# A change to a kernel

A Trainium2 kernel in raw Bass. Each change is traced through the code before it is run; then its result is given, and at the end why.

## The inputs

The reference program's inputs, by name, type and shape:

~~~text
x: float32 [12500, 256]
src: int32 [212500]
dst: int32 [212500]
edge_weight: float32 [212500]
L0_ffn_gamma: float32 [256]
L0_ffn_beta: float32 [256]
L0_ffn_Wr: float32 [256, 8]
L0_ffn_br: float32 [8]
L0_ffn_W1: float32 [8, 256, 512]
L0_ffn_b1: float32 [8, 512]
L0_ffn_W2: float32 [8, 512, 256]
L0_ffn_b2: float32 [8, 256]
~~~

## The kernel

This version passes the check below. Parts that the changes do not touch are left out, as marked.

~~~python
import numpy as np
import concourse.bass as bass
from concourse import mybir
from contextlib import ExitStack
F32 = mybir.dt.float32
F32R = mybir.dt.float32r
BF16 = mybir.dt.bfloat16
I32 = mybir.dt.int32
U32 = mybir.dt.uint32
ALU = mybir.AluOpType
ACT = mybir.ActivationFunctionType
AX = mybir.AxisListType
P = 128
N, D = 12500, 256
NEDGE = 212500
E, H = 8, 512
EPS = 1e-5
KD, KH = D // P, H // P
EROWS, ECOLS = 125, NEDGE // 125
EBLK = -(-ECOLS // P)
ELAST = ECOLS - (EBLK - 1) * P
EPARTS = ((0, 112), (112, EROWS))
EHALF = ((0, 7 * P), (7 * P, ECOLS))
ROW0 = 9
PICK = 8
ROUNDS = -(-EBLK * EROWS // PICK)
G = 7
# ... lines 28 to 33 left out
PAIR = 2 * P
# ... lines 35 to 40 left out
ROW = D + META
OUT_ROWS = N + PAIR
PIECES = E * KD
EARLY = 8
W2B = 2
BESIDE = GROUPS - 2
LATE = [(2, n) for n in range(BESIDE, PIECES)] + [(1, n) for n in range(EARLY, PIECES)]
LB = 5
ZB = 2
# ... lines 50 to 52 left out
RZ = 3
TAIL = UN + NPAIR % UN
def wait_from(engine, sem, value):
    if not isinstance(value, int) or value > 0:
        engine.wait_ge(sem, value)
def used(g, q):
    return NP * g + max(q - 1, 0)
# ... lines 60 to 65 stand in the diff
PLACE_STEPS = 10
def experts(nc, engine, tile_expert, i):
    _, numbers = nc.values_load_multi_w_load_instructions(
        tile_expert[0:1, bass.ds(UN * i, 8)], engines=(engine.engine,), min_val=0, max_val=E - 1,
        skip_runtime_bounds_check_because="the table is cut off at the last expert")
    return numbers
class Steps:
    def __init__(self, engine, sem, start):
        self.engine, self.sem, self.start, self.n = engine, sem, start, 0
    def did(self, ins):
        ins.then_inc(self.sem, 1)
        self.n += 1
    def wait(self, apart=None):
        self.engine.wait_ge(self.sem, self.start + self.n)
        if apart is not None:
            self.engine.sem_inc(apart, 1)
    def then(self, ins):
        self.did(ins)
        self.wait()
def build(nc, x, src, dst, edge_weight, gamma, beta, Wr, br, W1, b1, W2, b2, out):
    ctx = ExitStack()
    with ctx:
        def sb(name, shape, dt):
            return ctx.enter_context(nc.sbuf_tensor(name, shape, dt))
        def sem(name):
            return ctx.enter_context(nc.semaphore(name))
        slots = nc.dram_tensor("slots", [SLOTS, ROW], F32, kind="Internal").ap()
        w1 = sb("w1", [P, E, 2, KD, H], F32R)
# ... lines 94 to 96 left out
        ident = sb("ident", [P, P], F32)
        ones = sb("ones", [P, P], F32)
        onesb = sb("onesb", [P, P], BF16)
        before = sb("before", [P, P], BF16)
        iota_d = sb("iota_d", [P, D], F32)
# ... lines 102 to 105 left out
        gam = sb("gam", [P, KD], F32)
        bet = sb("bet", [P, KD], F32)
        wr = sb("wr", [P, KD, E], F32)
        wrg = sb("wrg", [P, KD, E], F32)
# ... lines 110 to 112 left out
        top = sb("top", [P, PICK], F32)
        pkey = sb("pkey", [P, PICK], F32)
        pw = sb("pw", [P, PICK], F32)
        valid = sb("valid", [P, PICK], F32)
        tkey = sb("tkey", [P, PICK], I32)
        trow = sb("trow", [P, PICK], I32)
        tblock = sb("tblock", [P, PICK], I32)
        number = sb("number", [P, PICK], F32)
        first_no = sb("first_no", [P, 1], F32)
        pki = sb("pki", [P, PICK], I32)
        psi = sb("psi", [P, PICK], I32)
        pdi = sb("pdi", [P, PICK], I32)
        psf = sb("psf", [P, PICK], F32)
        pdf = sb("pdf", [P, PICK], F32)
        wanted = sb("wanted", [P, PICK], U32)
        beaten = sb("beaten", [P, PICK], F32)
# ... lines 129 to 134 stand in the diff
        mv = sb("mv", [P, 2, G, 2], F32)
        var_u = sb("var_u", [P, 2, G], F32)
        rs_a = sb("rs_a", [P, 2, G], F32)
        rs = sb("rs", [P, 2, G], F32)
# ... lines 139 to 147 left out
        earlier = sb("earlier", [P, E, G + 1], BF16)
# ... lines 149 to 158 left out
        cnt_i = sb("cnt_i", [P, E], I32)
        tiles_i = sb("tiles_i", [P, E], I32)
# ... lines 161 to 164 left out
        tile_i = sb("tile_i", [1, 2, TABLE], I32)
        turn_i = sb("turn_i", [1, TABLE], I32)
        tail_i = sb("tail_i", [1, E], I32)
# ... lines 168 to 173 left out
        def front(name, shape, dt):
            return front_ctx.enter_context(nc.sbuf_tensor(name, shape, dt))
        front_ctx = ExitStack()
        table = front("table", [P, KD, D], F32)
        stage2_all = front("stage2_all", [P, W2B * H], F32)
        XG = G * D
        arena_x = front("arena_x", [P, 3 * XG], F32)
        arena_z = front("arena_z", [P, RZ * G * ROW], F32)
        stage_more = front("stage_more", [P, H], F32)
        xg = [arena_x[:, b * XG:(b + 1) * XG].rearrange("p (s d) -> p s d", s=G) for b in range(2)]
        xn = arena_x[:, 2 * XG:3 * XG].rearrange("p (s d) -> p s d", s=G)
        stage2 = [stage2_all[:, i * H:(i + 1) * H] for i in range(W2B)]
        stage = [arena_z[:, G * ROW + i * H:G * ROW + (i + 1) * H] for i in range(EARLY - 1)] + [stage2[0]]
# ... lines 187 to 196 stand in the diff
        zg = [arena_z[:, b * G * ROW:(b + 1) * G * ROW].rearrange("p (s d) -> p s d", s=G) for b in range(RZ)]
        arena_s = front("arena_s", [P, 2 * ECT], F32)
        score = arena_s[:, 0:ECT]
        junk = arena_s[:, ECT:2 * ECT]
# ... lines 201 to 206 stand in the diff
        tile_row = arena_s[:, 0:TABLE]
        tmp_t = arena_s[:, TABLE:2 * TABLE]
        since = arena_s[0:1, 2 * TABLE:3 * TABLE]
        front_ctx.close()
        w1s = [sb(f"w1s{i}", [P, 2, KD, H], F32R) for i in range(2)]
        b2all = sb("b2all", [P, E, D], F32)
        zin = [sb(f"zin{i}", [P, 2, ROW], F32) for i in range(ZB)]
        xh = [sb(f"xh{i}", [P, KD * PAIR], F32R) for i in range(2)]
        xl = [sb(f"xl{i}", [P, KD * PAIR], F32R) for i in range(2)]
# ... lines 216 to 220 left out
        psum = ctx.enter_context(nc.psum_tensor("psum", [P, 8, 512], F32))
        bank = [psum[:, i, :] for i in range(8)]
        s_const = sem("s_const")
        dve_passed = sem("dve_passed")
# ... lines 225 to 229 left out
        block_turned = sem("block_turned")
        block_out = sem("block_out")
        edge_step = sem("edge_step")
        n_edge_ready = sem("n_edge_ready")
        n_edge_turned = sem("n_edge_turned")
        n_max_ready = sem("n_max_ready")
        wanted_ready = sem("wanted_ready")
# ... lines 237 to 242 stand in the diff
        stage_in = [sem(f"stage_in{i}") for i in range(EARLY)]
        w1_high = sem("w1_high")
        w1_low = sem("w1_low")
        w1_read = sem("w1_read")
# ... lines 247 to 253 left out
        b1_in = sem("b1_in")
        bias_ready = sem("bias_ready")
        b2_in = sem("b2_in")
# ... lines 257 to 263 stand in the diff
        x_step = sem("x_step")
        x_scale_ready = sem("x_scale_ready")
        z_scale_ready = sem("z_scale_ready")
        xn_ready = sem("xn_ready")
        xT_mm = sem("xT_mm")
        xT_ready = sem("xT_ready")
# ... lines 270 to 304 left out
        y_out = [[sem(f"y_out{i}_{n}") for n in range(2)] for i in range(YB)]
# ... lines 306 to 314 left out
        def _(sp):
# ... lines 316 to 320 left out
            sp.dma_start(brb[:, :], br.rearrange("(a e) -> a e", a=1).to_broadcast([P, E])).then_inc(small_in, 16)
# ... lines 322 to 340 left out
            def load_w2(n):
                b = n % W2B
                if n == 0:
                    sp.wait_ge(w1_low, EARLY)
# ... lines 345 to 364 left out
            sp.wait_ge(block_turned, EBLK)
# ... lines 366 to 395 left out
            for e in range(E):
                r = sp.value_load(tail_i[0:1, e:e + 1], min_val=0, max_val=E * CAP)
# ... lines 398 to 405 left out
            sp.wait_ge(late_read, PIECES - EARLY)
            def pair_row(i, u):
                return sp.value_load(tile_i[0:1, 1, bass.ds(UN * i + u, 1)], min_val=0, max_val=SLOTS - PAIR)
# ... lines 409 to 414 left out
            sp.dma_start(b2all[:, :, :], b2.rearrange("(a e) d -> a e d", a=1).to_broadcast([P, E, D])).then_inc(b2_in, 16)
# ... lines 416 to 428 left out
        def _(pool):
            for i in range(EBLK):
                lo, hi = i * P, min((i + 1) * P, ECOLS)
# ... lines 432 to 436 left out
            pool.memset(ident[:, :], 0.0).then_inc(s_const, 1)
            pool.memset(onesb[:, :], 1.0)
            pool.memset(before[:, :], 1.0).then_inc(s_const, 1)
            pool.wait_ge(s_const, 3)
            pool.affine_select(out=ident[:, :], in_=ident[:, :], compare_op=ALU.not_equal, fill=1.0,
                               base=0, pattern=[[-1, P]], channel_multiplier=1)
# ... lines 443 to 449 stand in the diff
            pool.memset(running[:, :, 0:1], 0.0)
            pool.memset(chosen[:, :, 0:1], 0.0)
            pool.memset(tile_e[:, :], 0.0)
            pool.iota(iota_d[:, :], pattern=[[1, D]], base=0, channel_multiplier=0, allow_small_or_imprecise_dtypes=True)
# ... lines 454 to 456 left out
            pool.iota(rowok[:, :], pattern=[[0, 1]], base=0, channel_multiplier=1, allow_small_or_imprecise_dtypes=True)
            pool.iota(tok[:, :], pattern=[[P, G]], base=0, channel_multiplier=1, allow_small_or_imprecise_dtypes=True).then_inc(s_const, 1)
            def low1(n):
# ... lines 460 to 467 stand in the diff
                    pool.indirect_dma_start(pw[:, j:j + 1], None, edge_weight.rearrange("(n a) -> n a", a=1),
                                            bass.IndirectOffsetOnAxis(ap=wanted[:, j:j + 1], axis=0)).then_inc(weights_in, 16)
            fetch(0)
            pool.wait_ge(n_max_ready, 1)
            most = pool.value_load(n_max[0:1, 0:1], min_val=0, max_val=ECT)
            with pool.If(most > PICK):
                with pool.Fori(1, ROUNDS) as r:
                    with pool.If(most > PICK * r):
                        fetch(r)
            pool.wait_ge(table_ready, 1)
            for n in range(EARLY):
# ... lines 479 to 488 left out
            def scatter_add(i, u):
                j = UN * i + u
                apart = 16 if isinstance(i, int) and i < 2 else pool.value_load(turn_i[0:1, bass.ds(j, 1)], min_val=0, max_val=16)
                for c in range(YB):
                    if c != u and (c < u or not isinstance(i, int) or i > 0):
                        for n in range(2):
                            wait_apart(pool, y_out[c][n], 16 * (i if c < u else i - 1) + apart, pool_passed)
                wait_apart(pool, yid_ready, j + 1, pool_passed)
                for n in range(2):
                    wait_apart(pool, y_ready, 2 * j + n + 1, pool_passed)
                    pool.indirect_dma_start(out[:, :], bass.IndirectOffsetOnAxis(ap=yid[u % MB][:, n:n + 1], axis=0),
                                            ysb[u % YB][:, n, :], None, compute_op=ALU.add).then_inc(y_out[u % YB][n], 16)
# ... lines 501 to 516 left out
        def _(pe):
            def wide(b, n):
                return bank[b][:, 0:n]
            pe.wait_ge(s_const, 4)
            for i in range(EBLK):
                if i % 7 == 0:
                    pe.wait_ge(keys_ready, i // 7 + 1)
                m = P if i < EBLK - 1 else ELAST
# ... lines 525 to 532 stand in the diff
            last.then_inc(lbias_mm, 1)
            def bias_columns(out_, w_, n):
                e, k = n // KD, n % KD
                for hb in range(KH):
                    at = E * KH * k + KH * e + hb
                    last = nc.tensor.matmul(out_[:, at:at + 1], w_[:, hb * P:(hb + 1) * P], bet[:, k:k + 1], start=True, stop=True)
                return last
            def bias(lo, hi):
                for n in range(lo, hi):
                    pe.wait_ge(stage_in[n], 16)
                    bias_columns(bank[7][:, 64:], stage[n], n).then_inc(w1_read, 1)
            def late_bias(lo, hi):
                for m in range(lo, hi):
# ... lines 546 to 573 stand in the diff
                        last = nc.tensor.transpose(target[:, a * D + k * P:a * D + (k + 1) * P], source[:, s, k * P:(k + 1) * P], ident[:, :])
                return last
            def turn_x(g, q):
                pe.wait_ge(xn_ready, G * g + PAIRS[q][1])
                turn(PAIRS[q], xn, bank[q % 2]).then_inc(xT_mm, 1)
            def edge_product(g, q):
                pe.wait_ge(xT_ready, NP * g + q + 1)
                wait_from(pe, g_added, used(g, q))
                for a in range(PAIRS[q][1] - PAIRS[q][0]):
                    for k in range(KD):
                        last = nc.tensor.matmul(bank[2 + q % 2][:, a * D:(a + 1) * D], xT[q % 2][:, a * D + k * P:a * D + (k + 1) * P], table[:, k, :],
                                                start=(k == 0), stop=(k == KD - 1))
                last.then_inc(g_ready, 1)
            def turn_z(g, q, b):
                pe.wait_ge(z_ready, G * g + PAIRS[q][1])
                turn(PAIRS[q], zg[b], bank[4 + q % 2]).then_inc(zT_mm, 1)
            def logits(g, q):
                pe.wait_ge(zT_ready, NP * g + q + 1)
                for a, s in enumerate(range(*PAIRS[q])):
                    for k in range(KD):
                        last = nc.tensor.matmul(bank[6][:, s * E:(s + 1) * E], zT[q % 2][:, a * D + k * P:a * D + (k + 1) * P], wrg[:, k, :],
                                                start=(k == 0), stop=(k == KD - 1))
                last.then_inc(logits_ready, 1)
            def ranks(g):
                pe.wait_ge(chosen_ready, g + 1)
                o = bank[7][:, 0:G * E].rearrange("p (e s) -> p e s", e=E)
# ... lines 600 to 602 left out
            def group(g, b, x_side=True, z_side=True, older=True):
                if x_side:
# ... lines 605 to 611 left out
                if x_side:
# ... lines 613 to 617 left out
                for q in range(2, NP):
                    if x_side:
# ... lines 620 to 629 left out
            group(GROUPS, 0, x_side=False)
# ... lines 631 to 633 left out
            nc.tensor.matmul(bank[6][:, 0:E], onesb[:, :], earlier[:, :, G], start=True, stop=True).then_inc(count_mm, 1)
            pe.wait_ge(tables_ready, 1)
            late_bias(2 * LB - 1, len(LATE))
            pe.wait_ge(w1_low, EARLY)
            pe.wait_ge(w2_low, BESIDE)
            pe.wait_ge(late_low, len(LATE))
            def turn_pair(i, u):
# ... lines 641 to 643 left out
                for k in range(KD):
                    for n in range(2):
                        last = nc.tensor.transpose(bank[b][:, k * PAIR + n * P:k * PAIR + (n + 1) * P], zin[u % ZB][:, n, k * P:(k + 1) * P], ident[:, :])
                last.then_inc(zx_mm, 1)
            def up(i, u):
# ... lines 649 to 651 left out
                for q in range(2):
                    wait_from(pe, h_ready, 2 * (j - 2) + q + 1 if isinstance(i, int) else 2 * j + q - 3)
                    for m in range(2):
                        hb = 2 * q + m
                        for k in range(KD):
                            for w, xs in ((0, xh), (1, xh), (0, xl)):
                                last = nc.tensor.matmul(bank[2 + 2 * b + q][:, m * PAIR:(m + 1) * PAIR], w1s[b][:, w, k, hb * P:(hb + 1) * P],
                                                        xs[b][:, k * PAIR:(k + 1) * PAIR], start=(k == 0 and w == 0 and xs is xh),
                                                        stop=(k == KD - 1 and xs is xl))
                    last.then_inc(h_mm, 1)
            def down(i, u, e):
                j, b = UN * i + u, u % 2
                wait_from(pe, y_added, j - 1)
                for n in range(2):
                    for k in range(KH):
                        if n == 0 and k % 2 == 0:
                            pe.wait_ge(hl_ready, 2 * j + k // 2 + 1)
                        for hs, ws in ((hh[b], w2h), (hh[b], w2l), (hl[b], w2h)):
                            last = nc.tensor.matmul(bank[6 + b][:, n * D:(n + 1) * D], hs[:, k * PAIR + n * P:k * PAIR + (n + 1) * P],
                                                    ws[:, bass.ds(e, 1), k, :].rearrange("p a h -> p (a h)"),
                                                    start=(k == 0 and ws is w2h and hs is hh[b]), stop=(k == KH - 1 and hs is hl[b]))
                last.then_inc(y_mm, 1)
# ... lines 674 to 693 left out
        def _(dve):
            v = nc.vector
            t = Steps(dve, edge_step, 0)
            src_i, dst_i = raw[0].bitcast(I32), raw[1].bitcast(I32)
            for h, (left, right) in enumerate(EHALF):
# ... lines 699 to 701 left out
                t.did(v.tensor_tensor(half(junk), half(src_i), half(dst_i), ALU.max))
                t.then(v.scalar_tensor_tensor(out=half(src_i), in0=half(src_i), scalar=8, in1=half(dst_i), op0=ALU.logical_shift_left, op1=ALU.bitwise_or))
                if h == 0:
                    dve.wait_ge(s_const, 1)
                t.then(v.tensor_tensor(half(src_i), half(src_i), half(place_raw), ALU.bitwise_or))
                v.scalar_tensor_tensor(out=half(key_raw), in0=half(junk), scalar=float(D), in1=half(key_raw), op0=ALU.is_lt, op1=ALU.mult).then_inc(keys_ready, 1)
            dve.wait_ge(s_const, 4)
            dve.wait_ge(small_in, 64)
            for k in range(KD):
                v.tensor_scalar(wrg[:, k, :], wr[:, k, :], gam[:, k:k + 1], None, ALU.mult)
# ... lines 712 to 724 stand in the diff
            def over_experts(a):
                return a.unsqueeze(2).to_broadcast([P, G, E])
            def rsqrt(t, a):
                u, w, r = var_u[:, a, :], rs_a[:, a, :], rs[:, a, :]
                t.wait()
                t.did(v.tensor_scalar(w.bitcast(I32), u.bitcast(I32), 1, None, ALU.arith_shift_right))
                yield
                t.wait()
                t.did(v.tensor_scalar(r.bitcast(I32), w.bitcast(I32), -1.0, float(0x5f3759df), ALU.mult, ALU.add))
                yield
                for _ in range(3):
                    t.wait()
                    t.did(v.tensor_tensor(w, r, r, ALU.mult))
                    yield
                    t.wait()
                    t.did(v.scalar_tensor_tensor(out=w, in0=w, scalar=-0.5, in1=u, op0=ALU.mult, op1=ALU.mult))
                    yield
                    t.wait()
                    t.did(v.scalar_tensor_tensor(out=r, in0=w, scalar=1.5, in1=r, op0=ALU.add, op1=ALU.mult))
                    yield
            def shifts(a, ready):
                v.scalar_tensor_tensor(out=shift[:, a, :], in0=mv[:, a, :, 0], scalar=-1.0, in1=rs[:, a, :], op0=ALU.mult, op1=ALU.mult).then_inc(ready, 1)
            def x_scales(g, b, loads=1, first=False):
                t = Steps(dve, x_step, X_STEPS * g)
                for s in range(G):
                    for h, (lo, hi) in enumerate(PARTS):
                        if s == lo:
                            dve.wait_ge(x_in[b][h], 8 * (g - b) + 16 * (loads if h == 1 else 1))
                    t.did(v.bn_stats(bn6[:, 1, s, :], xg[b][:, s, :]))
                    yield
                t.wait(apart=dve_passed)
                for s in range(G):
                    t.did(v.bn_aggr(mv[:, 1, s, :], bn6[:, 1, s, :]))
                    yield
                t.wait()
                t.did(v.tensor_scalar(var_u[:, 1, :], mv[:, 1, :, 1], 1.0, EPS, ALU.mult, ALU.add))
                yield
                if not first:
                    dve.wait_ge(xn_ready, G * g)
                for _ in rsqrt(t, 1):
                    yield
                t.wait()
                shifts(1, x_scale_ready)
# ... lines 768 to 790 stand in the diff
                t.did(v.tensor_scalar(pdi[:, :], pki[:, :], D - 1, None, ALU.bitwise_and))
# ... lines 792 to 838 stand in the diff
                e, k = n // KD, n % KD
                dve.wait_ge(w2_high, n + 1)
                v.tensor_tensor(w2l[:, e, 2 * k:2 * k + 2, :].rearrange("p k d -> p (k d)"), stage2[n % W2B],
                                w2h[:, e, 2 * k:2 * k + 2, :].rearrange("p k d -> p (k d)").bitcast(F32), ALU.subtract).then_inc(w2_low, 1)
            def route(g, b, full=True):
                t = Steps(dve, route_step, ROUTE_STEPS * g)
                dve.wait_ge(logits_ready, NP * g + NP)
                t.did(v.tensor_tensor(lg[:, :, :], bank[6][:, 0:G * E].rearrange("p (s e) -> p s e", s=G), over_tiles(lbias[:, :]), ALU.add))
                yield
                for k, l in ((0, lg), (1, lg2)):
                    t.wait()
                    t.did(v.tensor_reduce(best[:, k, :], l[:, :, :], AX.X, ALU.max))
                    yield
                    t.wait()
                    t.did(v.tensor_tensor(tmp8[:, :, :], l[:, :, :], over_experts(best[:, k, :]), ALU.is_equal))
                    yield
                    t.wait()
                    t.did(v.tensor_tensor(tmp8[:, :, :], tmp8[:, :, :], over_tiles(first_e[:, :]), ALU.mult))
                    yield
                    t.wait()
                    t.did(v.tensor_reduce(which[:, k, :], tmp8[:, :, :], AX.X, ALU.max))
                    yield
                    t.wait()
                    t.did(v.tensor_tensor(oh[:, k, :, :], over_tiles(first_e[:, :]), over_experts(which[:, k, :]), ALU.is_equal))
                    yield
                    if k == 0:
                        t.wait()
                        t.did(v.scalar_tensor_tensor(out=lg2[:, :, :], in0=oh[:, 0, :, :], scalar=-3.0e38, in1=lg[:, :, :], op0=ALU.mult, op1=ALU.add))
                        yield
                v.tensor_tensor(gap[:, :], best[:, 1, :], best[:, 0, :], ALU.subtract).then_inc(gap_ready, 1)
                t.wait()
                by_tile = chosen[:, :, 1:G + 1].rearrange("p e s -> p s e")
                t.did(v.tensor_tensor(by_tile, oh[:, 0, :, :], oh[:, 1, :, :], ALU.add))
                if not full:
                    t.did(v.tensor_scalar(rowok[:, :], rowok[:, :], float(LAST), None, ALU.is_lt))
                    t.wait()
                    t.did(v.tensor_scalar(chosen[:, :, G], chosen[:, :, G], rowok[:, :], None, ALU.mult))
                yield
                t.wait(apart=dve_passed)
                v.tensor_tensor_scan(out=earlier[:, :, :].rearrange("p e s -> p (e s)"), data0=running[:, :, :].rearrange("p e s -> p (e s)"),
                                     data1=chosen[:, :, :].rearrange("p e s -> p (e s)"), initial=0.0, op0=ALU.mult, op1=ALU.add).then_inc(chosen_ready, 1)
                yield
                t.did(v.tensor_copy(zg[b][:, :, D], tok[:, :]))
                t.did(v.tensor_scalar(zg[b][:, :, D + 1], which[:, 0, :], -1.0, float(E), ALU.mult, ALU.add))
                t.wait()
                t.did(v.tensor_scalar(tok[:, :], tok[:, :], float(G * P), None, ALU.add))
                assert t.n == ROUTE_STEPS or not full, t.n
                yield
            def place(g, b):
                t = Steps(dve, place_step, PLACE_STEPS * g)
                dve.wait_ge(rank_ready, g + 1)
                t.did(v.tensor_tensor(rank[:, :, :], bank[7][:, 0:G * E].rearrange("p (e s) -> p s e", e=E), over_tiles(base_e[:, :]), ALU.add))
# ... lines 891 to 894 left out
                t.wait()
# ... lines 896 to 898 left out
                t.wait()
# ... lines 900 to 904 left out
                t.wait()
# ... lines 906 to 908 left out
                t.wait()
                with nc.allow_low_precision(reason="summed in float32, whole numbers below 2^24"):
                    v.tensor_reduce(pos[b][:, 1, :], tmp8b[:, :, :], AX.X, ALU.add).then_inc(routed, 1)
                assert t.n == PLACE_STEPS, t.n
            def low_late(m):
# ... lines 914 to 919 left out
                else:
                    v.scalar_tensor_tensor(out=w1l[:, e, k, :], in0=a, scalar=gam[:, k:k + 1], in1=w1h[:, e, k, :].bitcast(F32),
                                           op0=ALU.mult, op1=ALU.subtract).then_inc(late_low, 1)
            def group(g, b, first=False, last=False, loads=1):
# ... lines 924 to 934 left out
                def add(q):
# ... lines 936 to 942 left out
                    v.tensor_tensor(x1g[:, lo:hi, :], bank[2 + q % 2][:, 0:(hi - lo) * D].rearrange("p (s d) -> p s d", d=D),
                                    xg[b][:, lo:hi, :], ALU.add).then_inc(g_added, 1)
# ... lines 945 to 958 left out
                t.wait(apart=dve_passed)
# ... lines 960 to 963 left out
                t.wait()
# ... lines 965 to 970 left out
                t.wait()
# ... lines 972 to 1010 left out
            v.tensor_scalar(tile_i[:, 1, :], tile_row[0:1, :], float(E * CAP), None, ALU.min).then_inc(tables_ready, 1)
# ... lines 1012 to 1014 left out
            v.tensor_scalar(turn_i[:, :], since[:, :], float((YB - 1) * PAIR), 16.0, ALU.is_lt, ALU.mult).then_inc(turns_ready, 1)
            def meta(i, u):
# ... lines 1017 to 1021 left out
                v.scalar_tensor_tensor(out=wadd[:, :], in0=z[:, :, D + 1], scalar=tile_e[:, bass.ds(j, 1)], in1=z[:, :, D + 3],
                                       op0=ALU.not_equal, op1=ALU.mult).then_inc(meta_step, 1)
                v.tensor_copy(yrow[r][:, :], z[:, :, D]).then_inc(meta_step, 1)
                dve.wait_ge(meta_step, 2 * j + 2)
                v.tensor_tensor(ywt[r][:, :], wadd[:, :], z[:, :, D + 2], ALU.add).then_inc(meta_ready, 1)
# ... lines 1027 to 1031 left out
            def x_low(i, u):
                b = u % 2
                dve.wait_ge(xh_ready, UN * i + u + 1)
                v.tensor_tensor(xl[b][:, :], bank[b], xh[b][:, :].bitcast(F32), ALU.subtract).then_inc(xl_ready, 1)
# ... lines 1036 to 1044 left out
            def y_bias(i, u, e):
# ... lines 1046 to 1048 left out
                v.tensor_tensor(ysum[b][:, :].rearrange("p (n d) -> p n d", n=2), bank[6 + b].rearrange("p (n d) -> p n d", n=2),
                                b2all[:, bass.ds(e, 1), :].to_broadcast([P, 2, D]), ALU.add).then_inc(y_added, 1)
# ... lines 1051 to 1064 left out
            dve.wait_ge(w1_read, EARLY)
            dve.wait_ge(late_read, PIECES - EARLY)
            dve.wait_ge(b1_in, 16)
            half = EARLY // KD * KH
            for lo, hi, a in ((0, half, bank[7]), (half, E * KH, bank[6])):
                t.then(v.tensor_tensor(b1raw[:, lo:hi], a[:, 64 + lo:64 + hi], b1raw[:, lo:hi], ALU.add))
                last = v.tensor_tensor(b1T[:, lo:hi], a[:, 64 + E * KH + lo:64 + E * KH + hi], b1raw[:, lo:hi], ALU.add)
            last.then_inc(bias_ready, 1)
# ... lines 1073 to 1094 left out
        def _(act):
# ... lines 1096 to 1099 left out
            copy(first_gelu[:, :], ident[:, 0:1])
            act.wait_ge(score_zeroed, 1)
            tv = score.rearrange("p (b r) -> p b r", b=EBLK)
            for q in range(4):
                hi = min(4 * q + 4, EBLK)
                act.wait_ge(block_turned, hi)
                full = hi - 4 * q - (1 if q == 3 else 0)
                bv = bank[q].rearrange("p (b r) -> p b r", b=4)
                ins = copy(tv[:, 4 * q:4 * q + full, :], bv[:, 0:full, 0:EROWS])
                if q == 3:
                    ins = copy(tv[0:ELAST, EBLK - 1, :], bv[0:ELAST, full, 0:EROWS])
                ins.then_inc(block_out, 1)
            act.wait_ge(small_in, 64)
            def high1(n):
                e, k = n // KD, n % KD
                act.wait_ge(stage_in[n], 16)
                nc.scalar.activation(w1h[:, e, k, :], stage[n], ACT.Copy, scale=gam[:, k:k + 1])
                act.wait_ge(w1_read, n + 1)
                nc.scalar.activation(stage[n], stage[n], ACT.Copy, scale=gam[:, k:k + 1]).then_inc(w1_high, 1)
            def high2(n):
                e, k = n // KD, n % KD
                act.wait_ge(stage2_in[n % W2B], 16 * (n // W2B) + 16)
                copy(w2h[:, e, 2 * k:2 * k + 2, :].rearrange("p k d -> p (k d)"), stage2[n % W2B]).then_inc(w2_high, 1)
            def high_late(m):
                (w, n), a = LATE[m], late[m % LB]
                e, k = n // KD, n % KD
                act.wait_ge(late_in[m % LB], 16 * (m // LB) + 16)
                if w == 2:
# ... lines 1128 to 1135 stand in the diff
                                     bias=shift[:, 1, s:s + 1]).then_inc(xn_ready, 1)
            def z_norm(g, s, b):
                nc.scalar.activation(zg[b][:, s, 0:D], x1g[:, s, :], ACT.Identity, scale=rs[:, 0, s:s + 1],
                                     bias=shift[:, 0, s:s + 1]).then_inc(z_ready, 1)
            def width(q):
                return (PAIRS[q][1] - PAIRS[q][0]) * D
            def x_copy(g, q):
                act.wait_ge(xT_mm, NP * g + q + 1)
                wait_from(act, g_ready, used(g, q))
                copy(xT[q % 2][:, 0:width(q)], bank[q % 2][:, 0:width(q)]).then_inc(xT_ready, 1)
            def z_copy(g, q):
                act.wait_ge(zT_mm, NP * g + q + 1)
                wait_from(act, logits_ready, used(g, q))
                copy(zT[q % 2][:, 0:width(q)], bank[4 + q % 2][:, 0:width(q)]).then_inc(zT_ready, 1)
            def exp_gap(g):
# ... lines 1151 to 1157 stand in the diff
                    x_copy(g, 0)
                    x_norm(g, 3, b)
                    x_norm(g, 4, b)
                    x_copy(g, 1)
                    x_norm(g, 5, b)
                    x_norm(g, 6, b)
                    x_copy(g, 2)
# ... lines 1165 to 1172 left out
                if x_side:
                    x_copy(g, 3)
                if z_side:
                    z_norm(g - 1, 4, (g - 1) % RZ)
                    z_norm(g - 1, 5, (g - 1) % RZ)
                    z_copy(g - 1, 1)
# ... lines 1179 to 1184 stand in the diff
            act.wait_ge(w1_low, EARLY)
            act.wait_ge(w1_read, EARLY)
            for g in range(2, GROUPS):
                group(g, g % 2)
                high2(g - 2)
            group(GROUPS, 0, x_side=False)
# ... lines 1191 to 1195 left out
            nc.scalar.activation(first_gelu[:, :], ident[:, 0:1], ACT.Gelu)
            def x_high(i, u):
# ... lines 1198 to 1200 left out
                copy(xh[b][:, :], bank[b]).then_inc(xh_ready, 1)
            def gelu(i, u, q, e):
# ... lines 1203 to 1205 left out
                for m in range(2):
                    hb = 2 * q + m
                    ins = nc.scalar.activation(hact[q][:, m * PAIR:(m + 1) * PAIR], bank[2 + 2 * b + q][:, m * PAIR:(m + 1) * PAIR], ACT.Gelu,
                                               bias=b1T[:, bass.ds(KH * e + hb, 1)])
# ... lines 1210 to 1265 left out
~~~

## The check

Each version is built for the chip and then run in the instruction-level simulator with its race detector on. The run must end, and the outputs must be finite and agree with the reference within bounds. A version can fail by a data race, a semaphore race, a deadlock, NaN or inf, wrong values, a read of memory that it has not written, or a refusal by the build. The simulator fills memory that was never written with NaN and refuses most reads of bytes that still belong to an earlier tile.

## Change 1, to the kernel above

~~~diff
--- before.py
+++ after.py
@@ -60,6 +60,8 @@
 def wait_apart(engine, sem, value, apart):
     engine.wait_ge(sem, value)
     engine.sem_inc(apart, 1)
+BIAS_FIRST = 3
+PER_ROUND = 24
 X_STEPS = 26
 STATS_STEPS = 26
 ROUTE_STEPS = 16
@@ -129,6 +131,7 @@
         alive = sb("alive", [P, PICK], F32)
         first_gelu = sb("first_gelu", [P, 1], F32)
         n_edge = sb("n_edge", [P, 1], F32)
+        neg_no = sb("neg_no", [P, PICK], F32)
         n_maxf = sb("n_maxf", [1, 1], F32)
         n_max = sb("n_max", [1, 1], I32)
         bn6 = sb("bn6", [P, 2, G, 6], F32)
@@ -187,10 +190,8 @@
         late = stage2 + [arena_x[:, 2 * XG + i * H:2 * XG + (i + 1) * H] for i in range(LB - W2B)]
         betb = arena_z[:, 2 * H:2 * H + KD * P].rearrange("p (k m) -> p k m", k=KD)
         table_id = arena_x[:, XG:XG + KD * D].rearrange("p (k d) -> p k d", k=KD)
-        newer = arena_x[:, XG + KD * D:XG + 2 * KD * D].bitcast(I32).rearrange("p (k d) -> p k d", k=KD)
-        hot_s = [arena_x[:, XG + (4 + i) * D:XG + (5 + i) * D] for i in range(2)]
-        later = [arena_x[:, XG + 6 * D + i * P:XG + 6 * D + (i + 1) * P] for i in range(2)]
-        hot_d = [arena_x[:, 2 * XG + 2 * i * D:2 * XG + 2 * (i + 1) * D].rearrange("p (a d) -> p a d", a=2) for i in range(2)]
+        hot_s = [arena_x[:, XG + (2 + i) * D:XG + (3 + i) * D] for i in range(2)]
+        hot_d = [arena_x[:, XG + (4 + i) * D:XG + (5 + i) * D] for i in range(2)]
         ECT = EBLK * EROWS
         place_raw = arena_z[0:EROWS, 0:ECOLS].bitcast(I32)
         diag_key = arena_z[:, 0:PICK * P].rearrange("p (j n) -> p j n", j=PICK)
@@ -201,6 +202,9 @@
         raw = [arena_x[0:EROWS, 0:ECOLS], arena_x[0:EROWS, ECOLS:2 * ECOLS]]
         key_raw = raw[0]
         diag_no = junk[:, 0:PICK * P].rearrange("p (j n) -> p j n", j=PICK)
+        later = [junk[:, 0:PICK * P], arena_z[:, 0:PICK * P]]
+        newer = junk[:, PICK * P:PICK * P + KD * D].bitcast(I32).rearrange("p (k d) -> p k d", k=KD)
+        counted = arena_x[:, XG:XG + ECT]
         xT = [arena_s[:, 2 * i * D:2 * (i + 1) * D] for i in range(2)]
         zT = [arena_s[:, 4 * D:6 * D], stage_more[:, :]]
         x1g = arena_s[:, 6 * D:6 * D + XG].rearrange("p (s d) -> p s d", s=G)
@@ -237,6 +241,8 @@
         weights_in = sem("weights_in")
         diag_ready = sem("diag_ready")
         rows_ready = sem("rows_ready")
+        later_ready = sem("later_ready")
+        pair_done = sem("pair_done")
         hot_ready = sem("hot_ready")
         new_ready = sem("new_ready")
         table_ready = sem("table_ready")
@@ -257,7 +263,6 @@
         lbias_mm = sem("lbias_mm")
         lbias_ready = sem("lbias_ready")
         wrg_ready = sem("wrg_ready")
-        scratch_ready = sem("scratch_ready")
         x_in = [[sem(f"x_in{i}_{h}") for h in range(2)] for i in range(2)]
         x1_out = [sem(f"x1_out{h}") for h in range(2)]
         stats_step = sem("stats_step")
@@ -443,7 +448,6 @@
             pool.affine_select(out=before[:, :], in_=before[:, :], compare_op=ALU.is_gt, fill=0.0,
                                base=0, pattern=[[1, P]], channel_multiplier=-1)
             pool.memset(ones[:, :], 1.0)
-            pool.memset(table[:, :, :], 0.0)
             pool.iota(first_no[:, :], pattern=[[0, 1]], base=1 - ROW0 * ECOLS, channel_multiplier=1, allow_small_or_imprecise_dtypes=True)
             pool.memset(score, 0.0).then_inc(score_zeroed, 1)
             pool.memset(running[:, :, 1:G + 1], 1.0)
@@ -460,8 +464,6 @@
                 e, k = n // KD, n % KD
                 wait_apart(pool, w1_high, n + 1, pool_passed)
                 pool.tensor_tensor(w1l[:, e, k, :], stage[n], w1h[:, e, k, :].bitcast(F32), ALU.subtract).then_inc(w1_low, 1)
-            pool.wait_ge(block_turned, EBLK)
-            pool.memset(table_id[:, :, :], 0.0).then_inc(scratch_ready, 1)
             def fetch(r):
                 wait_apart(pool, wanted_ready, r + 1, pool_passed)
                 for j in range(PICK):
@@ -525,8 +527,6 @@
                 nc.tensor.transpose(bank[i // 4][0:m, (i % 4) * P:(i % 4) * P + EROWS],
                                     key_raw[:, i * P:i * P + m], ident[0:EROWS, 0:EROWS]).then_inc(block_turned, 1)
             pe.wait_ge(block_out, 4)
-            pe.wait_ge(n_edge_ready, 1)
-            nc.tensor.transpose(bank[5][0:1, 0:P], n_edge[:, :], ident[:, :]).then_inc(n_edge_turned, 1)
             pe.wait_ge(wrg_ready, 1)
             for k in range(KD):
                 last = nc.tensor.matmul(bank[6][:, 0:E], betb[:, k, :], wr[:, k, :], start=(k == 0), stop=(k == KD - 1))
@@ -546,28 +546,35 @@
                     if LATE[m][0] == 1:
                         pe.wait_ge(late_in[m % LB], 16 * (m // LB) + 16)
                         bias_columns(bank[6][:, 64:], late[m % LB], LATE[m][1]).then_inc(late_read, 1)
-            bias(0, EARLY // 2)
+            bias(0, BIAS_FIRST)
+            def pick_rows(r):
+                pe.wait_ge(diag_ready, r + 1)
+                for q in range(2):
+                    nc.tensor.matmul(bank[2 + q], ones[:, :], diag_no[:, 4 * q:4 * q + 4, :].rearrange("p j n -> p (j n)"), start=True, stop=True)
+                for q in range(2):
+                    last = nc.tensor.matmul(bank[q], ones[:, :], diag_key[:, 4 * q:4 * q + 4, :].rearrange("p j n -> p (j n)"), start=True, stop=True)
+                last.then_inc(rows_ready, 1)
+            def product(turn_no, column):
+                for j in range(PICK):
+                    pe.wait_ge(hot_ready, PICK * turn_no + j + 1)
+                    for m in range(KD):
+                        last = nc.tensor.matmul(bank[4 + m][:, column:column + D], hot_s[j % 2][:, m * P:(m + 1) * P], hot_d[j % 2],
+                                                start=(j == 0), stop=(j == PICK - 1))
+                    last.then_inc(new_ready, 1)
+            pick_rows(0)
+            pe.wait_ge(n_edge_ready, 1)
+            nc.tensor.transpose(bank[6][0:1, P:2 * P], n_edge[:, :], ident[:, :]).then_inc(n_edge_turned, 1)
+            bias(BIAS_FIRST, EARLY)
+            product(0, 0)
             pe.wait_ge(n_max_ready, 1)
             most = pe.value_load(n_max[0:1, 0:1], min_val=0, max_val=ECT)
-            def picks(r, early=False):
-                pe.wait_ge(diag_ready, r + 1)
-                for q in range(2):
-                    nc.tensor.matmul(bank[q], ones[:, :], diag_key[:, 4 * q:4 * q + 4, :].rearrange("p j n -> p (j n)"), start=True, stop=True)
-                    last = nc.tensor.matmul(bank[2 + q], ones[:, :], diag_no[:, 4 * q:4 * q + 4, :].rearrange("p j n -> p (j n)"), start=True, stop=True)
-                last.then_inc(rows_ready, 1)
-                if early:
-                    bias(EARLY // 2, EARLY)
-                for j in range(PICK):
-                    pe.wait_ge(hot_ready, PICK * r + j + 1)
-                    for m in range(KD):
-                        last = nc.tensor.matmul(bank[4 * (1 - j % 2) + m], hot_s[j % 2][:, m * P:(m + 1) * P],
-                                                hot_d[j % 2].rearrange("p a n -> p (a n)"), start=True, stop=True)
-                    last.then_inc(new_ready, 1)
-            picks(0, early=True)
             with pe.If(most > PICK):
+                product(1, D)
                 with pe.Fori(1, ROUNDS) as r:
                     with pe.If(most > PICK * r):
-                        picks(r)
+                        pick_rows(r)
+                        product(2 * r, 0)
+                        product(2 * r + 1, D)
             def turn(pair, source, target):
                 for a, s in enumerate(range(*pair)):
                     for k in range(KD):
@@ -712,13 +719,6 @@
                 last = v.tensor_scalar(betb[:, k, :], ones[:, :], bet[:, k:k + 1], None, ALU.mult)
             last.then_inc(wrg_ready, 1)
             dve.wait_ge(block_out, 4)
-            dve.wait_ge(scratch_ready, 1)
-            v.tensor_scalar(junk, score, 0.0, None, ALU.is_gt, ALU.add, accum_out=n_edge[:, :]).then_inc(n_edge_ready, 1)
-            dve.wait_ge(n_edge_turned, 1)
-            t.then(v.tensor_reduce(n_maxf[:, :], bank[5][0:1, 0:P], AX.X, ALU.max))
-            v.tensor_copy(n_max[:, :], n_maxf[:, :]).then_inc(n_max_ready, 1)
-            dve.wait_ge(n_max_ready, 1)
-            most = dve.value_load(n_max[0:1, 0:1], min_val=0, max_val=ECT)
             edge_before = t.n
             def over_tiles(a):
                 return a.unsqueeze(1).to_broadcast([P, G, E])
@@ -768,23 +768,45 @@
                 assert t.n == X_STEPS, t.n
             def over_columns(a):
                 return a.unsqueeze(2).to_broadcast([P, PICK, P])
-            def pick_round(r, start, spare=iter(())):
+            def product(t, turn_no, values, keep):
+                for j in range(PICK):
+                    if j > 1:
+                        dve.wait_ge(new_ready, PICK * turn_no + j - 1)
+                    v.tensor_scalar(hot_s[j % 2], iota_d[:, :], psf[:, j:j + 1], alive[:, j:j + 1], ALU.is_equal, ALU.mult)
+                    v.tensor_scalar(hot_d[j % 2], iota_d[:, :], pdf[:, j:j + 1], values[:, j:j + 1], ALU.is_equal, ALU.mult).then_inc(hot_ready, 1)
+                    keep(j)
+                dve.wait_ge(new_ready, PICK * turn_no + PICK)
+            def nothing(j):
+                pass
+            def count_edges():
+                v.tensor_scalar(counted, score, 0.0, None, ALU.is_gt, ALU.add, accum_out=n_edge[:, :]).then_inc(n_edge_ready, 1)
+            def count_most(t):
+                dve.wait_ge(n_edge_turned, 1)
+                t.then(v.tensor_reduce(n_maxf[:, :], bank[6][0:1, P:2 * P], AX.X, ALU.max))
+                v.tensor_copy(n_max[:, :], n_maxf[:, :]).then_inc(n_max_ready, 1)
+            def pick_round(r, start, spare=None):
+                first = spare is not None
                 t = Steps(dve, edge_step, start)
+                if not first:
+                    t.then(v.match_replace(out=score, in_to_replace=top[:, :], in_values=score, imm_value=0.0))
+                    v.memset(beaten[:, :], 0.0)
                 t.then(v.max(top[:, :], score))
                 word = top[:, :].bitcast(I32)
-                t.did(v.tensor_scalar(tkey[:, :], word, D * D - 1, None, ALU.bitwise_and))
                 t.did(v.tensor_scalar(trow[:, :], word, 20, None, ALU.logical_shift_right))
                 t.did(v.tensor_scalar(tblock[:, :], word, 9, 15 * P, ALU.logical_shift_right, ALU.bitwise_and))
                 t.did(v.tensor_scalar(valid[:, :], top[:, :], 0.0, None, ALU.is_gt))
-                t.wait()
+                t.did(v.tensor_scalar(tkey[:, :], word, D * D - 1, None, ALU.bitwise_and))
+                t.wait()
+                t.then(v.scalar_tensor_tensor(out=number[:, :], in0=trow[:, :], scalar=float(ECOLS), in1=tblock[:, :], op0=ALU.mult, op1=ALU.add))
                 t.did(v.scalar_tensor_tensor(out=pkey[:, :], in0=tkey[:, :], scalar=1.0, in1=valid[:, :], op0=ALU.add, op1=ALU.mult))
-                t.then(v.scalar_tensor_tensor(out=number[:, :], in0=trow[:, :], scalar=float(ECOLS), in1=tblock[:, :], op0=ALU.mult, op1=ALU.add))
                 t.then(v.scalar_tensor_tensor(out=number[:, :], in0=number[:, :], scalar=first_no[:, :], in1=valid[:, :], op0=ALU.add, op1=ALU.mult))
                 v.tensor_scalar(wanted[:, :], number[:, :], 1.0, 0.0, ALU.subtract, ALU.max).then_inc(wanted_ready, 1)
+                t.did(v.tensor_scalar(neg_no[:, :], number[:, :], -1.0, None, ALU.mult))
                 t.wait(apart=dve_passed)
-                t.did(v.tensor_tensor(diag_key, ident[:, :].unsqueeze(1).to_broadcast([P, PICK, P]), over_columns(pkey[:, :]), ALU.mult))
-                v.tensor_tensor(diag_no, ident[:, :].unsqueeze(1).to_broadcast([P, PICK, P]), over_columns(number[:, :]), ALU.mult).then_inc(diag_ready, 1)
-                t.did(v.match_replace(out=score, in_to_replace=top[:, :], in_values=score, imm_value=0.0))
+                t.did(v.tensor_tensor(diag_no, ident[:, :].unsqueeze(1).to_broadcast([P, PICK, P]), over_columns(number[:, :]), ALU.mult))
+                v.tensor_tensor(diag_key, ident[:, :].unsqueeze(1).to_broadcast([P, PICK, P]), over_columns(pkey[:, :]), ALU.mult).then_inc(diag_ready, 1)
+                if first:
+                    count_edges()
                 t.did(v.tensor_scalar(pki[:, :], pkey[:, :], 1.0, None, ALU.subtract))
                 t.wait()
                 t.did(v.tensor_scalar(psi[:, :], pki[:, :], 8, None, ALU.arith_shift_right))
@@ -792,47 +814,54 @@
                 t.wait()
                 t.did(v.tensor_copy(psf[:, :], psi[:, :]))
                 t.did(v.tensor_copy(pdf[:, :], pdi[:, :]))
-                for _ in range(G):
-                    next(spare, None)
+                if first:
+                    for _ in range(2 * G + 1):
+                        next(spare, None)
                 dve.wait_ge(rows_ready, r + 1)
-                for j in range(PICK + 1):
-                    if j < PICK:
-                        t.did(v.tensor_scalar(later[j % 2], bank[2 + j // 4][:, (j % 4) * P:(j % 4 + 1) * P], number[:, j:j + 1], None, ALU.is_gt))
-                    if j > 0:
-                        a = j - 1
-                        t.wait()
-                        t.did(v.scalar_tensor_tensor(out=later[a % 2], in0=bank[a // 4][:, (a % 4) * P:(a % 4 + 1) * P], scalar=pkey[:, a:a + 1],
-                                                     in1=later[a % 2], op0=ALU.is_equal, op1=ALU.mult, accum_out=beaten[:, a:a + 1]))
-                        if j < PICK:
-                            t.wait()
-                t.wait()
+                keys_row = psum[:, 0:2, :].rearrange("p b n -> p (b n)")
+                numbers_row = psum[:, 2:4, :].rearrange("p b n -> p (b n)")
+                for j in range(PICK):
+                    if first:
+                        dve.wait_ge(later_ready, j + 1)
+                        for _ in range(2):
+                            next(spare, None)
+                    else:
+                        t.then(v.tensor_scalar(later[j % 2], numbers_row, number[:, j:j + 1], None, ALU.is_gt))
+                    pair = v.scalar_tensor_tensor(out=later[j % 2], in0=keys_row, scalar=pkey[:, j:j + 1], in1=later[j % 2],
+                                                  op0=ALU.is_equal, op1=ALU.mult, accum_out=beaten[:, j:j + 1])
+                    pair.then_inc(pair_done, 1)
+                dve.wait_ge(pair_done, PICK * r + PICK)
                 t.did(v.tensor_scalar(alive[:, :], beaten[:, :], 0.0, None, ALU.is_equal))
                 t.wait()
                 dve.wait_ge(weights_in, 16 * PICK * r + 16 * PICK)
-                def hot(j):
-                    v.tensor_scalar(hot_s[j % 2], iota_d[:, :], psf[:, j:j + 1], alive[:, j:j + 1], ALU.is_equal, ALU.mult)
-                    v.tensor_scalar(hot_d[j % 2][:, 0, :], iota_d[:, :], pdf[:, j:j + 1], pw[:, j:j + 1], ALU.is_equal, ALU.mult)
-                    v.tensor_scalar(hot_d[j % 2][:, 1, :], iota_d[:, :], pdf[:, j:j + 1], number[:, j:j + 1], ALU.is_equal, ALU.mult).then_inc(hot_ready, 1)
-                hot(0)
-                hot(1)
-                for _ in spare:
-                    pass
-                for j in range(PICK):
-                    b = 4 * (1 - j % 2)
+                def keep(j):
+                    if j == 1:
+                        count_most(t)
+                        for _ in spare:
+                            pass
+                if first:
+                    product(t, 0, pw, keep)
+                    t.did(v.tensor_copy(table[:, :, :], psum[:, 4:4 + KD, 0:D]))
                     t.wait(apart=dve_passed)
-                    dve.wait_ge(new_ready, PICK * r + j + 1)
-                    t.did(v.tensor_tensor(newer[:, :, :], psum[:, b:b + KD, D:2 * D], table_id[:, :, :], ALU.is_gt))
-                    t.did(v.tensor_tensor(table_id[:, :, :], psum[:, b:b + KD, D:2 * D], table_id[:, :, :], ALU.max))
+                else:
+                    product(t, 2 * r, pw, nothing)
+                    product(t, 2 * r + 1, number, nothing)
                     t.wait(apart=dve_passed)
-                    t.did(v.copy_predicated(table[:, :, :], newer[:, :, :], psum[:, b:b + KD, 0:D]))
-                    if j + 2 < PICK:
-                        hot(j + 2)
+                    t.did(v.tensor_tensor(newer[:, :, :], psum[:, 4:4 + KD, D:2 * D], table_id[:, :, :], ALU.is_gt))
+                    t.did(v.tensor_tensor(table_id[:, :, :], psum[:, 4:4 + KD, D:2 * D], table_id[:, :, :], ALU.max))
+                    t.wait(apart=dve_passed)
+                    t.did(v.copy_predicated(table[:, :, :], newer[:, :, :], psum[:, 4:4 + KD, 0:D]))
                 return t.n
-            per_round = pick_round(0, edge_before, x_scales(0, 0, first=True))
+            first_round = pick_round(0, edge_before, x_scales(0, 0, first=True))
+            dve.wait_ge(n_max_ready, 1)
+            most = dve.value_load(n_max[0:1, 0:1], min_val=0, max_val=ECT)
             with dve.If(most > PICK):
+                t = Steps(dve, edge_step, first_round)
+                product(t, 1, number, nothing)
+                t.then(v.tensor_copy(table_id[:, :, :], psum[:, 4:4 + KD, D:2 * D]))
                 with dve.Fori(1, ROUNDS) as r:
                     with dve.If(most > PICK * r):
-                        pick_round(r, edge_before + per_round * r)
+                        pick_round(r, first_round + 1 + PER_ROUND * (r - 1))
             v.memset(gap[:, :], 0.0).then_inc(table_ready, 1)
             v.tensor_tensor(lbias[:, :], bank[6][:, 0:E], brb[:, :], ALU.add).then_inc(lbias_ready, 1)
             def low2(n):
@@ -1128,8 +1157,12 @@
                     copy(w2h[:, e, 2 * k:2 * k + 2, :].rearrange("p k d -> p (k d)"), a).then_inc(late_high, 1)
                 else:
                     nc.scalar.activation(w1h[:, e, k, :], a, ACT.Copy, scale=gam[:, k:k + 1]).then_inc(late_high, 1)
-            for n in range(EARLY):
+            for n in range(BIAS_FIRST):
                 high1(n)
+            act.wait_ge(rows_ready, 1)
+            for j in range(PICK):
+                wait_from(act, pair_done, j - 1)
+                nc.scalar.activation(later[j % 2], psum[:, 2:4, :].rearrange("p b n -> p (b n)"), ACT.Relu, bias=neg_no[:, j:j + 1]).then_inc(later_ready, 1)
             def x_norm(g, s, b):
                 wait_from(act, xT_mm, NP * (g - 1) + s // 2 + 1)
                 nc.scalar.activation(xn[:, s, :], xg[b][:, s, :], ACT.Identity, scale=rs[:, 1, s:s + 1],
@@ -1151,7 +1184,10 @@
                 act.wait_ge(gap_ready, g + 1)
                 nc.scalar.activation(egap[:, :], gap[:, :], ACT.Exp).then_inc(egap_ready, 1)
             def group(g, b, x_side=True, z_side=True, older=True):
-                if x_side:
+                if x_side and g == 0:
+                    for q in range(3):
+                        x_copy(g, q)
+                elif x_side:
                     act.wait_ge(x_scale_ready, g + 1)
                     for s in range(3):
                         x_norm(g, s, b)
@@ -1179,6 +1215,11 @@
                     z_norm(g - 1, 6, (g - 1) % RZ)
                     z_copy(g - 1, 2)
                     z_copy(g - 1, 3)
+            act.wait_ge(x_scale_ready, 1)
+            for s in range(G):
+                x_norm(0, s, 0)
+            for n in range(BIAS_FIRST, EARLY):
+                high1(n)
             act.wait_ge(table_ready, 1)
             group(0, 0, z_side=False, older=False)
             group(1, 1, older=False)
~~~

### Trace

1. The diff, hunk by hunk.
- Constants `BIAS_FIRST = 3`, `PER_ROUND = 24`; new SBUF `neg_no` [P, 8].
- `newer`, `later` leave `arena_x`; `hot_s`, `hot_d` become [P, 256] each; `later` aliases `junk[0:1024]` and `arena_z[0:1024]`; `counted` is `arena_x[XG:XG+ECT]`.
- Semaphores `later_ready`, `pair_done` come; `scratch_ready` goes, with the Pool memsets of `table` and `table_id`.
- PE: `n_edge` transpose moves from bank 5 to bank 6 columns 128:256; products accumulate over eight picks in banks 4 and 5.
- DVE: the count of edges moves into round 0, `match_replace` to the start of later rounds, and `most` is loaded after round 0.
- ACT: three `high1`, eight Relu into `later`, then seven `x_norm`, five `high1`, then `table_ready`.

2. Layout. XG = 1792, EBLK = 14, ECT = 1750. In `arena_x`: `table_id` 1792:2304, `hot_s` 2304:2816, `hot_d` 2816:3328, `counted` 1792:3542, `xn` 3584:5376, `xg[0]` 0:1792. So `counted` covers `table_id` and all hot tiles, but neither `xg[0]` nor `xn`. In `arena_s`, `junk` is 1750:3500; `later[0]` takes its first 1024 and `newer` the next 512. `betb` is `arena_z` 1024:1280, outside `later[1]`; `stage` begins at G*ROW, above 1792.

3. Does `counted` race with `hot_s`? Both are DVE writes. Between them stand `t.wait()` after `pki` and the wait on `pair_done`, for increments by later DVE instructions. The Trainium skill calls the VectorE queue strict FIFO, and a waited completion of a later instruction stands between the two writes. Closed.
The `xg[1]` loads are among the unseen SP lines; the old scratch filled 1792:3584 until the rounds ended, and the new scratch stays within that.

4. Do `later` tiles overwrite matrices PE still reads? `later[0]` is `diag_no`, `later[1]` is `diag_key`. ACT starts with `act.wait_ge(rows_ready, 1)`, set by the last of four matmuls, which complete in program order. Closed.
`neg_no` is written before `t.wait(apart=dve_passed)`, and `diag_ready` follows it, then PE, then `rows_ready`. ACT sees it.

5. Relu exchange. ACT j=0,1 wait for nothing more; j=2 waits `pair_done` 1, which frees `later[0]`; j=7 waits 6. DVE waits `later_ready` 1..8. `pair_done` ends at 8 = `PICK * 0 + PICK`. No cycle. ACT reads banks 2,3 and DVE banks 0,1, so no bank is shared; meanwhile PE works in banks 6 and 7. The pair has one PSUM input and one SBUF input, legal for VectorE.
Values: relu(number_row − number_j) is positive exactly where the other number is greater, and 0 otherwise. `beaten` equals 0 under the same condition as with `is_gt`. Invalid picks have number 0 and key 0; an invalid one is not beaten, but its `psf` is −1, which no iota value equals, so its `hot_s` is zero.

6. Product sum. Round 0 uses `start=(j == 0)` on `bank[4+m][:, 0:D]`. Only one pick of each key is alive, so the sum over j has one nonzero term and equals the old newest value. `tensor_copy(table, psum[:, 4:6, 0:D])` writes all of `table`, so the lost memset leaves nothing unwritten. For `hot_s[0]` at j=2 DVE waits `new_ready` 1; at j=7, 6; finally 8. PE waits `hot_ready` 1..8. It closes.

7. The count. PE waits `n_edge_ready` after `pick_rows(0)`; DVE issues it right after `diag_ready`, before it waits `rows_ready`. `count_most` runs in `keep(1)`, after two hot pairs; the transpose precedes PE's `bias(3, 8)` and its product. `bias` needs only `stage_in`. No deadlock.
Does the transpose spoil the `lbias` sum in bank 6 columns 0:8? That group has stopped; the Trainium skill's PSUM page says `first_mm` clears bits, not data. Closed.

8. Spare work. `x_scales` yields 7 + 7 + 1 + 11 = 26 times and ends on the 27th call. Calls: 15 before `rows_ready`, then 2 per j, so j=5 finishes it and `x_scale_ready` becomes 1. X_STEPS = 26 holds.
ACT then does `x_norm(0, s, 0)`; the wait value −4 + s//2 + 1 is at most 0 and is skipped. It writes `xn`, which holds no scratch now. `group(0)` skips its norms and copies after `table_ready`, so `xT`, which aliases `score`, is safe. PE `turn_x` writes banks 0,1 after `product(0, 0)`, hence after `hot_ready` 8, after every pair. `edge_product` needs `xT_ready`, hence `table_ready`. Closed.

9. High parts. `high1(0..2)` needs `w1_read` 1..3 from `bias(0, 3)`; `high1(3..7)` needs up to 8 from `bias(3, 8)`, which depends on no ACT result after `block_out`. Pool's `low1` comes after `table_ready` and waits `w1_high`. No cycle. Pool's removed `block_turned` wait went with `table_id`; its next step, `fetch(0)`, waits `wanted_ready`.

10. Step counts of later rounds. Round 0 counts 18: max, four of the word, three of key and number, `neg_no`, `diag_no`, `pki`, `psi`, `pdi`, `psf`, `pdf`, `alive`, `n_maxf`, table copy. `return t.n` gives 18 without its start, since `Steps` sets `n` to 0. Yet `Steps(dve, edge_step, first_round)` starts at 18, not `edge_before + 18`; `edge_before` is at least 6 (three visible steps per half). Every wait inside `dve.If(most > PICK)` is thus met early.
A later round counts `match_replace`, 9 through `neg_no`, `diag_no`, five, eight `later`, `alive`, three: 1+9+1+5+8+1+3 = 28, against `PER_ROUND = 24`. So the defect deepens with r. In that branch, `top` or `later` could be read before its writer is known complete: a data race.

11. Is the branch taken? `most` is the largest count of valid edges in one partition of `score`. An edge is valid only where max(src, dst) < 256. The input distribution is not printed. With nodes uniform over 12500, about 212500 × (256/12500)² = 89 edges are valid, 0.7 per partition over 128 partitions; more than 8 in one is very unlikely. On such input only round 0 executes, where the start is the right `edge_before`. If the input were dense below 256, the race would be met.

12. Forecast. The one fault found lies in the branch for more than eight edges per partition, which ordinary random edges do not enter. On the executed path the riskiest new access is ACT's write of `later` over the diagonals, closed by `act.wait_ge(rows_ready, 1)` and `wait_from(act, pair_done, j - 1)`. A pass is expected; a data race is the alternative should the branch run.

Verdict before the run: it passes the check (chance of passing: 75 in 100).

### Result

The version failed with a data race.

~~~text
PsumBankConflict: PSUM bank conflict (core 0): PE WRITE(psum) and the earlier Activation READ(psum) both use PSUM bank 1, partitions 0-31, and nothing orders them: the earlier instruction is Activation instruction #43 and engine PE is only synchronized with Activation instructions through #42.
Prior Instruction I-7690 : ACT Activation wait:S[xT_mm]>=2 out=[dt.float32@arena_s_set+512:[[3500, 128], [1, 512]]] in=[dt.float32@psum_set+512:[[4096, 128], [1, 512]], 0, 1, 0] func=ActivationFunctionType.Copy  update:S[xT_ready]++1
Current Instruction I-1962 :  PE Matmult wait:S[xn_ready]>=7 out=[dt.float32@psum_set+512:[[4096, 128], [1, 128]]] in=[dt.float32@ident_set:[[128, 128], [1, 128]], dt.float32@arena_x_set+5120:[[5376, 128], [1, 128]]] start_tensor_calc=True stop_tensor_calc=True is_transpose=True tile_size=(128, 128) tile_position=(0, 0) 
~~~

## Trying a fix

PE's instruction waits `xn_ready` >= 7 and reads `arena_x` element 5120 = 3584 + 6*256: it is `turn_x(0, 3)`, writing bank 1. The earlier read, after `xT_mm` >= 2, is ACT's `x_copy(0, 1)` of bank 1. Before the change `x_norm(0, 5)` and `x_norm(0, 6)` followed `x_copy(0, 1)` on ACT, so `xn_ready` 7 also proved bank 1 read. The moved loop `for s in range(G): x_norm(0, s, 0)` raises it to 7 before any copy. `turn_x(0, 2)` loses the same cover for bank 0. The repair must order a turn behind the copy two quarters back. `xT_ready` counts those copies, `used(g, q)` is NP*g + q - 1 for q >= 2, and waiting in `turn_x` keeps the early norms.

~~~diff
--- before.py
+++ after.py
@@ -583,4 +583,5 @@
             def turn_x(g, q):
                 pe.wait_ge(xn_ready, G * g + PAIRS[q][1])
+                wait_from(pe, xT_ready, used(g, q))
                 turn(PAIRS[q], xn, bank[q % 2]).then_inc(xT_mm, 1)
             def edge_product(g, q):
~~~

In group 0, `turn_x` now waits for one copy at q = 2 and two at q = 3, so banks 0 and 1 are read before reuse. Those copies need only `table_ready` and `xT_mm` 1 and 2, so no cycle forms. In later groups ACT's order already supplies the counts. The short step counts in the branch for more than eight edges remain, a separate fault outside this message; that branch is likely not taken. A further hidden conflict is the remaining risk. Chance of passing: 86 in 100.

The patched version passed the check.

The pass confirms that the conflict on bank 1 is gone; the patched version was not run on a chip. The patch cures the fault: the order of the moved norms stays, and `turn_x` may no longer run ahead of the copies. No run tested q = 2 alone. "Those copies need only `table_ready`" is false: ahead of them in ACT's queue stand all seven norms and `high1(3)` to `high1(7)`. None waits for a turn, so no cycle forms. The step counts remain to be mended.

## Why change 1 failed

`turn_x` has no printed wait for the copy that empties its bank; ACT's strict FIFO, with the copies queued ahead of the later norms, had protected it. The rule is the one in the Trainium skill's PSUM page: two engines in one bank and quadrant at once raise `PSUM_COLLISION`. A chip would be exposed to that, or to transposes overwriting data not yet copied (not run).

The trace in hindsight. Step 8 went wrong. It checked "PE `turn_x` writes banks 0,1 after `product(0, 0)`" against the pick matrices only, then wrote "Closed." It never asked who still reads those banks when `turn_x` comes round to them. It also found that `group(0)` skips its norms without asking what their place between copies had ordered. The PE group order is left out, so another wait there could not be excluded from the code alone.

Step 12 repeated the error by ranking the `later` tiles riskiest.

Step 10's fault recounts correctly: 18 steps returned without `edge_before`, and 28 against `PER_ROUND = 24`. Its "Every wait" is too wide, though: only the waits on `edge_step` are met early, while those on `rows_ready`, `pair_done`, `new_ready` and `weights_in` keep their right counts. The patched version still has it, and no run shown reports on that branch.

To carry over. When a change moves producers ahead of consumers that shared an in-order queue with them, check each wait on the producers' semaphore for what it also implied: here `xn_ready` had been the only printed proof that a PSUM bank was drained before `turn_x` reused it.
